# A change to a kernel

A Trainium2 kernel in raw Bass. Each change is traced through the code before it is run; then its result is given, and at the end why.

## The inputs

From the reference program:

~~~python
kernel_name = 'mk_gnn_preln_d2_gnn_r8_747c07'
~~~

The reference program's inputs, by name, type and shape:

~~~text
x: float32 [12500, 64]
src: int32 [200000]
dst: int32 [200000]
edge_attr_64: float32 [200000, 64]
L0_gnn_W_l: float32 [64, 256]
L0_gnn_b_l: float32 [256]
L0_gnn_W_r: float32 [64, 256]
L0_gnn_b_r: float32 [256]
L0_gnn_W_e: float32 [64, 256]
L0_gnn_att: float32 [4, 64]
L0_gnn_bias: float32 [64]
L0_gnn_gamma: float32 [64]
L0_gnn_beta: float32 [64]
L1_gnn_w_l: float32 [64, 64]
L1_gnn_w_r: float32 [64, 64]
L1_gnn_b: float32 [64]
~~~

## The kernel

This version passes the check below. Parts that the changes do not touch are left out, as marked.

~~~python
import numpy as np
N, E, F, H = 12500, 200000, 64, 4
NB = 98
NP = NB * 128
NT = 1563
NS = 1664
G = 128
NIT = NS // G
NHALF = NS // 16
WC = 66
MC = H * WC
AC = 329
CH = NS * 128 // 32
BIGNEG = -1.0e30
def build(nc, x, src_t, dst_t, dfirst, ea, w_l, b_l, w_r, b_r, w_e, rep, bias, v_l, v_r, cst, trow, out):
    import concourse.bass as bass
    from concourse import mybir
    f32, bf16, i32 = mybir.dt.float32, mybir.dt.bfloat16, mybir.dt.int32
    ALU, ACT, AX = mybir.AluOpType, mybir.ActivationFunctionType, mybir.AxisListType
    ds = bass.ds
    V, A, P, Q, S = nc.vector, nc.scalar, nc.tensor, nc.gpsimd, nc.sync
    def sb(name, shape, dt=f32):
        return nc.alloc_sbuf_tensor(name, shape, dt).ap()
    def dram(name, shape, dt=f32):
        return nc.dram_tensor(name, shape, dt, kind="Internal").ap()
    BIG = sb("BIG", [128, 26000 + NS * 4])
    AL = sb("AL", [128, NS * 4])
    LM = BIG[:, 26000:26000 + NS * 4]
    X0, SCR = BIG[:, 0:NB * F], BIG[:, NB * F:2 * NB * F]
    def tab(k):
        return BIG[:, 12560 + k * NS:12560 + (k + 1) * NS]
    X = AL[:, 0:NB * F]
    C = sb("C", [128, 128 + 128 + 13 + 2])
    ident, iota, sidx, padm = C[:, 0:128], C[:, 128:256], C[:, 256:269], C[:, 269:270]
    pidx = C[:, 270:271]
    R = sb("R", [128, 16, AC])
# ... lines 37 to 40 left out
    Wb = BIG[0:1, 32070:32070 + 2 * MC].rearrange("p (t c) -> p t c", c=MC)
    a8 = sb("a8", [128, MC])
    REP = sb("REP", [128, 256 + 192])
    Wl2 = sb("Wl2", [128, 2, F])
    allone = sb("allone", [128, 128])
    ones = allone[0:1, :]
    ZR = sb("ZR", [128, 4096])
    zall = ZR[:, 0:2048].rearrange("p (s t f) -> p s t f", t=2, f=F)
    zring = ZR.rearrange("p (s t f) -> p s t f", t=2, f=F)
    zo = Rf[:, 528:1040].rearrange("p (t c) -> p t c", c=256)
    tmp = sb("tmp", [128, MC])
    oh = ZR[:, 2048:4096].rearrange("p (q s n) -> p q s n", q=4, n=128)
    mS = sb("mS", [128, 4, 16], i32)
    mR = sb("mR", [128, 4, 16])
    alq = sb("alq", [128, 2, 64])
    lmS = sb("lmS", [128, 4, 64])
    sm = sb("sm", [128, 17, NB])
    bT = sm.rearrange("p k b -> p (k b)")[0:1, 0:NS].bitcast(i32)
    sc2 = sb("sc2", [128, 3])
# ... lines 60 to 65 left out
    PS = nc.alloc_psum_tensor("PS", [128, 8, 512], f32).ap()
    hD = dram("hD", [NP, F])
    h2D = dram("h2D", [NP, F])
    keyD = dram("keyD", [1, NS * 128 + 2])
    metaS = dram("metaS", [NHALF + 2, 128, 16], i32)
    metaR = dram("metaR", [NHALF + 2, 128, 16])
    relF = dram("relF", [128, NS])
    relD = dram("relD", [NHALF + 1, 16 * 128], bf16)
    tabD = dram("tabD", [3, NS], i32)
    zD = dram("zD", [NS // 4, 128, 8 * F])
    lmD = dram("lmD", [128, (NHALF + 2) * 64])
    class Tick:
        def __init__(self, name):
            self.s, self.n = nc.alloc_semaphore(name), 0
        def on(self, ins, k=1):
            ins.then_inc(self.s, k)
            self.n += k
            return ins
        def wait(self, *engines):
            for e in engines:
                e.wait_ge(self.s, self.n)
    class Flow:
        def __init__(self, name):
            self.s, self.n, self.eng = nc.alloc_semaphore(name), 0, None
        def take(self, eng, k=1):
            assert self.eng in (None, eng)
            self.eng = eng
            self.n += k
            eng.wait_ge(self.s, self.n)
        def close(self):
            if self.n:
                self.eng.wait_ge(self.s, self.n).then_inc(self.s, -self.n)
            self.n, self.eng = 0, None
    def take1(eng, sem):
        eng.wait_ge(sem, 1).then_inc(sem, -1)
    def close(*flows):
        for f in flows:
            f.close()
    sv, sa, sp, sg = Tick("sv"), Tick("sa"), Tick("sp"), Tick("sg")
    nsem = [0]
    def dsem():
        nsem[0] += 1
        return Tick(f"d{nsem[0]}")
    def dma(eng, o, i, t):
        t.on(eng.dma_start(o, i), 16)
    def v(ins):
        sv.on(ins)
        sv.wait(V)
    def barrier():
        nc.all_engine_barrier()
    def bc(ap, shape):
        return ap.to_broadcast(shape)
    dW, dC, dX, dT = dsem(), dsem(), dsem(), dsem()
    X03, X3 = (t.rearrange("p (b f) -> p b f", f=F) for t in (X0, X))
    dF = tab(7)[0:1, 0:NT].bitcast(i32)
    dma(A, dF, dfirst, dT)
    TR = tab(8)[0:1, 0:NT]
    dma(S, TR, trow, dT)
    dma(A, C, cst, dC)
    dT.wait(S)
    dma(S, X03, x.rearrange("(b p) f -> p b f", p=128), dX)
    def by_head(t, rows):
        return t[rows, :].rearrange("p (h c) -> p h c", c=WC)
# ... lines 129 to 135 left out
    sg.on(Q.memset(Wr, 0.0))
    sg.wait(S)
    for t in range(2):
        dma(S, Wr4[64 * t:64 * t + 64, t, :, 0:F], w_r.rearrange("k (h f) -> k h f", f=F), dW)
# ... lines 140 to 144 left out
    ONE = tab(1)[:, 0:NT]
# ... lines 146 to 148 left out
    pad = zall[0:1, 0, 0, 0:1]
    sg.on(Q.memset(pad, -5.0))
    dK = dsem()
    sg.wait(S)
    dma(S, keyD[:, 0:1], pad, dK)
    dma(S, keyD[:, NS * 128 + 1:NS * 128 + 2], pad, dK)
    TB, CMP = tab(0), tab(6)[:, 0:NT]
    dT.wait(V)
    dC.wait(V, P)
    prow, fbi = tab(9)[0:1, 0:NT], tab(10)[0:1, 0:NT].bitcast(i32)
    v(V.tensor_scalar(fbi, dF, 7, None, ALU.arith_shift_right))
    v(V.tensor_copy(prow, fbi))
    v(V.tensor_tensor(prow, prow, TR, ALU.add))
    v(V.memset(prow[:, 0:1], 0.0))
    sv.wait(P)
    sg.wait(P)
    for c in range(4):
        w = min(512, NT - 512 * c)
        sp.on(P.matmul(PS[:, c, 0:w], ones, prow[:, 512 * c:512 * c + w], start=True, stop=True))
    sp.wait(A)
    for c in range(4):
        w = min(512, NT - 512 * c)
        sa.on(A.copy(TB[:, 512 * c:512 * c + w], PS[:, c, 0:w]))
    sa.wait(V)
    sg.wait(V)
    cnt, bst, b128, eoff, bcl = (sm[:, i, 0:13] for i in range(11, 16))
    for k in range(13):
        v(V.scalar_tensor_tensor(CMP, TB[:, 0:NT], sidx[:, k:k + 1], ONE, ALU.is_le, ALU.mult, accum_out=cnt[:, k:k + 1]))
    v(V.tensor_scalar(cnt, cnt, -1.0, None, ALU.add))
# ... lines 178 to 181 left out
    tI = sb("tI", [128, 3, 13], i32)
    v(V.tensor_copy(tI[:, 0, :], cnt))
    v(V.tensor_copy(tI[:, 1, :], bcl))
    v(V.tensor_copy(tI[:, 2, :], eoff))
    sv.wait(Q, S)
    dG, dB = dsem(), dsem()
    dI = tab(2).bitcast(i32).rearrange("p (k e) -> p k e", e=128)
    sI = tab(3).bitcast(i32).rearrange("p (k e) -> p k e", e=128)
    for k in range(13):
        for o, t in ((dI, dst_t), (sI, src_t)):
            dG.on(Q.indirect_dma_start(o[:, k, :], None, t,
                                       bass.IndirectOffsetOnAxis(tI[:, 0, k:k + 1], 0)), 16)
    with nc.allow_non_contiguous_dma(reason="two small tables, once"):
        for r in range(2):
            dma(S, tabD[r, :].rearrange("(k p) -> p k", p=128), tI[:, 1 + r, :], dB)
    dB.wait(S)
    halves = slice(0, NB // 2), slice(NB // 2, NB)
    def squared(to, frm):
        sv.wait(A)
        sa.on(A.activation(to, frm, ACT.Square))
        return sa.n
    def layernorm_relu(xin, hout, s3, t0, to, t):
        mean, var, rstd = sm[:, t0, :], sm[:, t0 + 1, :], sm[:, t0 + 2, :]
        to, full, there = to.rearrange("(b p) f -> p b f", p=128), [128, NB // 2, F], []
        for b in halves:
            v(V.tensor_reduce(mean[:, b], xin[:, b], AX.X, ALU.add))
            v(V.tensor_scalar(mean[:, b], mean[:, b], 1.0 / F, None, ALU.mult))
            v(V.tensor_tensor(hout[:, b], xin[:, b], bc(mean[:, b].unsqueeze(2), full), ALU.subtract))
            there.append(squared(s3[:, b], hout[:, b]))
        for k, b in enumerate(halves):
            V.wait_ge(sa.s, there[k])
            v(V.tensor_reduce(var[:, b], s3[:, b], AX.X, ALU.add))
            v(V.tensor_scalar(var[:, b], var[:, b], 1.0 / F, 1e-5, ALU.mult, ALU.add))
            sv.wait(A)
            sa.on(A.activation(var[:, b], var[:, b], ACT.Sqrt))
            there[k] = sa.n
        for k, b in enumerate(halves):
            V.wait_ge(sa.s, there[k])
            v(V.reciprocal(rstd[:, b], var[:, b]))
            v(V.scalar_tensor_tensor(hout[:, b], hout[:, b], 0.0, bc(rstd[:, b].unsqueeze(2), full), ALU.max, ALU.mult))
            sv.wait(S)
            dma(S, to[:, b], hout[:, b], t)
    dX.wait(V)
    H0 = AL[:, 0:NB * F]
    H03 = H0.rearrange("p (b f) -> p b f", f=F)
    dH = dsem()
    layernorm_relu(X03, H03, SCR.rearrange("p (b f) -> p b f", f=F), 8, hD, dH)
    dG.wait(V)
    RELf, SF, DFf, V1, V2 = tab(4), tab(5), tab(6), tab(7), tab(8)
    REL, DF = (t.rearrange("p (k e) -> p k e", e=128) for t in (RELf, DFf))
    v(V.tensor_copy(SF, tab(3).bitcast(i32)))
    v(V.tensor_copy(DFf, tab(2).bitcast(i32)))
    for k in range(13):
        sv.on(V.tensor_scalar(REL[:, k, :], DF[:, k, :], b128[:, k:k + 1], None, ALU.subtract))
    sv.wait(V, P)
    RB = BIG[:, 31200:31200 + NS // 2].bitcast(bf16)
    v(V.tensor_copy(RB, RELf))
    sv.wait(S)
    tI3, slot = sb("tI3", [128, 13], i32), sm[:, 6, 0:13]
    v(V.tensor_scalar(tI3, tI[:, 0, :], 127, None, ALU.bitwise_and))
    v(V.tensor_copy(slot, tI3))
    v(V.tensor_scalar(slot, slot, float(F), None, ALU.mult))
    v(V.tensor_copy(tI3, slot))
    sv.wait(S)
    with nc.allow_non_contiguous_dma(reason="a small table, once"):
        dma(S, tabD[2, :].rearrange("(k p) -> p k", p=128), tI3, dB)
    dM = dsem()
    dma(S, relD[0:NHALF].rearrange("(k a) (b e) -> (a b) k e", a=8, e=128), RB.rearrange("p (k e) -> p k e", e=128), dM)
    dma(S, relD[NHALF:NHALF + 1].rearrange("a (b e) -> (a b) e", e=128), RB[0:16, 0:128], dM)
    v(V.tensor_scalar(V1, RELf, 0.0, None, ALU.is_ge))
    v(V.scalar_tensor_tensor(V2, RELf, 127.0, V1, ALU.is_le, ALU.mult))
    v(V.scalar_tensor_tensor(V1, DFf, 1.0, V2, ALU.add, ALU.mult))
    v(V.tensor_scalar(V2, V1, -1.0, None, ALU.add))
    sv.wait(S)
    dma(S, keyD[:, 1:1 + NS * 128].rearrange("o (k p e) -> (o p) k e", p=128, e=128),
        V2.rearrange("p (k e) -> p k e", e=128), dK)
    MR, MS = tab(9), tab(10).bitcast(i32)
    for which, frm, to in ((0, RELf, MR), (1, SF, MS)):
        for k in range(13):
            bk = which * 4 + k // 4
            sp.on(P.transpose(PS[:, bk, (k % 4) * 128:(k % 4) * 128 + 128], frm[:, k * 128:k * 128 + 128], ident))
        sp.wait(V)
        for q in range(4):
            w = min(512, NS - 512 * q)
            sv.on(V.tensor_copy(to[:, 512 * q:512 * q + w], PS[:, which * 4 + q, 0:w]))
    sv.wait(S)
    MR3 = MR.rearrange("p (a c) -> p a c", c=16)
    dma(S, relF, MR, dM)
    dma(S, metaR[0:NHALF].rearrange("a p c -> p a c"), MR3, dM)
    dma(S, metaR[NHALF:NHALF + 2].rearrange("a p c -> p a c"), MR3[:, 0:2, :], dM)
    MS3 = MS.rearrange("p (a c) -> p a c", c=16)
    dma(S, metaS[0:NHALF].rearrange("a p c -> p a c"), MS3, dM)
    dma(S, metaS[NHALF:NHALF + 2].rearrange("a p c -> p a c"), MS3[:, 0:2, :], dM)
    dW.wait(V, P)
    sg.wait(V)
    lin = sm[:, 5, 0:4]
    prod = tmp[:, 0:256].rearrange("p (h f) -> p h f", f=F)
    attv = REP[:, 0:256].rearrange("p (h f) -> p h f", f=F)
    def extend(w4, n):
        v(V.tensor_tensor(prod[n], w4[:, :, 0:F], attv[n], ALU.mult))
        v(V.tensor_reduce(lin[n], prod[n], AX.X, ALU.add))
        v(V.tensor_scalar(w4[:, :, 64], lin[n], 0.2, None, ALU.mult))
        v(V.tensor_scalar(w4[:, :, 65], lin[n], -0.2, None, ALU.mult))
# ... lines 285 to 293 left out
    sv.wait(S)
    dB.wait(S)
    dma(S, bT, tabD[0:1, :], dB)
    barrier()
    sp.on(P.matmul(PS[:, 0, 0:MC], ones, Wb[:, 0, :], start=True, stop=True))
    sp.wait(V)
    v(V.tensor_copy(tmp, PS[:, 0, 0:MC]))
    sv.wait(P, S)
    dM.wait(S)
    dK.wait(S)
    D, dD = BIG[:, 25998:25998 + CH + 2], dsem()
    kf = keyD[0, :]
    for h in range(4):
        dma(S, D[h:128:4, :], bass.AP(kf.tensor, 0, [[CH, 32], [1, CH + 2]]), dD)
    z4 = zo.rearrange("p t (u c) -> p (t u) c", c=128)
    at = {}
    for p in range(NB // 2 + 1):
# ... lines 311 to 319 left out
        if p >= 1:
            p -= 1
            P.wait_ge(sa.s, at["copy", p])
            for b in (2 * p, 2 * p + 1):
                if b >= 6:
                    P.wait_ge(sv.s, at["out", b - 6])
                m = PS[:, 2 + b % 6, 0:MC]
# ... lines 327 to 330 left out
                at["out", b] = sv.n
    dB.wait(S, V, P)
    dH.wait(S, Q)
    barrier()
    def sems(name, n):
        return [nc.alloc_semaphore(f"{name}{i}") for i in range(n)]
    def flows(name, n):
        return [Flow(f"{name}{i}") for i in range(n)]
    NQ = G // 4
    hs = sems("hs", 16)
    assert [q.num for q in hs] == list(range(hs[0].num, hs[0].num + 16))
    es, st, ms, mr, mb, mf = flows("es", 8), flows("st", 8), flows("ms", 4), flows("mr", 4), flows("mb", 2), flows("mf", 2)
    gf, t_rdy, zo_rdy, oh_rdy, m_rdy, free1, wt_rdy, go, fin = flows("p1_", 9)
    for k in (0, 8):
        Q.inc_swdge_sem(hs[k:k + 8], [64] * 8, mode="add")
# ... lines 346 to 349 left out
    def load_src(row, slot):
        S.dma_start(mS[:, slot, :], metaS[row, :, :].rearrange("a p c -> (a p) c")).then_inc(ms[slot].s, 16)
    msf = Flow("msf")
    S.sem_inc(msf.s, 2)
    for half in range(2):
        load_src(ds(half, 1), half)
    barrier()
    def load_rel_turned(row, p):
        S.dma_start(rB[:, p, :, :].rearrange("p s e -> p (s e)"),
                    relD[row, :].rearrange("a c -> (a c)").partition_broadcast(128)).then_inc(mb[p].s, 16)
    TAKE1 = [2, 1, 0] + [1] * 29
    def scores_of(p):
        return PS[:, 2 + 2 * (p % 3):4 + 2 * (p % 3), 0:MC]
    class Table:
        made = {}
        def __init__(self, eng, tab, i, name, top, span=G, some=16):
            self.eng, self.tab, self.i, self.top, self.span, self.some = eng, tab, i, top, span, some
            if name not in self.made:
                self.made[name] = [eng.alloc_register(f"{name}{j}") for j in range(16)]
            self.regs = self.made[name]
        def __call__(self, j):
            if j % self.some == 0:
                r = j % 16
                self.eng.load(self.regs[r:r + self.some], self.tab[0:1, ds(self.i * self.span + j, self.some)])
            return self.eng.snap(self.regs[j % 16], min_val=0, max_val=self.top)
    def ahead(eng, ap):
        eng.lower_ap(ap)
        return ap
    def load_rel(row, slot):
        S.dma_start(mR[:, slot, :], metaR[row, :, :].rearrange("a p c -> (a p) c")).then_inc(mr[slot].s, 16)
    iota_ps = PS[:, 7, 384:512]
    def onehots(q):
        k = q % 4
        return V.tensor_tensor(oh[:, q % 4, :, :], bc(iota_ps.unsqueeze(1), [128, 4, 128]),
                               bc(mR[:, (q // 4) % 4, 4 * k:4 * k + 4].unsqueeze(2), [128, 4, 128]), ALU.is_equal)
    def onehots_turned(q):
        p = (q // 4) % 2
        if q % 4 == 0:
            mb[p].take(V, 16)
        k = q % 4
        return V.tensor_scalar(ohT[:, q % 2, :, :], rB[:, p, 4 * k:4 * k + 4, :], pidx, None, ALU.is_equal)
    load_rel_turned(ds(0, 1), 0)
# ... lines 392 to 394 left out
    def load_edges():
        with S.Fori(0, NS // 64) as i:
            et = Table(S, tabD[1:2, :], i, "e", NT * 128 - 128, 64)
            for j in range(64):
                half = j // 16
                if j % 16 == 4:
                    msf.take(S)
                    load_src(ds(i * 4 + half + 2, 1), (half + 2) % 4)
                if j % 16 == 8:
                    mf[(half + 1) % 2].take(S)
                    load_rel_turned(ds(i * 4 + half + 1, 1), (half + 1) % 2)
                if j % 4 == 0:
                    st[(j // 4) % 8].take(S, 16)
                    S.sem_inc(gf.s, 1)
                S.dma_start(zring[:, j % 32, 1, :], ea[ds(et(j), 128), :]).then_inc(es[(j // 4) % 8].s, 16)
            close(*st, *mf, msf)
    def gather_sources():
        with Q.Fori(0, NS // 64):
            for j in range(64):
                q = j // 4
                if j % 16 == 0:
                    Q.inc_swdge_sem(hs[q:q + 4], [64] * 4, mode="sub")
                    Q.sem_inc(go.s, 1)
                    ms[j // 16].take(Q, 16)
                if j % 4 == 0:
                    gf.take(Q)
                Q.indirect_dma_start(zring[:, j % 32, 0, :], None, hD,
                                     bass.IndirectOffsetOnAxis(mS[:, j // 16, j % 16:j % 16 + 1], 0)
                                     ).then_inc(hs[q], 16)
            close(*ms, gf)
    def score_products():
        with P.Fori(0, NS // 64) as i:
            pt = Table(P, bT, i, "pb", NB - 1, 64)
            def turn(p):
                for j in (2 * p, 2 * p + 1):
                    if j % 16 == 0:
                        take1(P, go.s)
                    if j % 4 == 0:
                        P.wait_ge(hs[j // 4], 64)
                        es[(j // 4) % 8].take(P, 64)
                    ins = P.transpose(PS[:, p % 2, (j % 2) * 128:(j % 2) * 128 + 128],
                                      zring[:, j % 32, :, :].rearrange("p t f -> p (t f)"), ident)
                ins.then_inc(t_rdy.s, 1)
            def products(p):
                if TAKE1[p]:
                    free1.take(P, TAKE1[p])
                zo_rdy.take(P)
                for j in (2 * p, 2 * p + 1):
                    xr = ahead(P, BIG[:, ds(pt(j) * MC, MC)])
                    if j % 4 == 0:
                        oh_rdy.take(P)
                    m = scores_of(p)[:, j % 2, :]
                    P.matmul(m, zo[:, p % 2, (j % 2) * 128:(j % 2) * 128 + 128], Wz, start=True, stop=False)
                    ins = P.matmul(m, ohT[:, (j // 4) % 2, j % 4, :], xr, start=False, stop=True)
                ins.then_inc(m_rdy.s, 1)
            turn(0)
            for p in range(32):
                if p + 1 < 32:
                    turn(p + 1)
                products(p)
            close(*es, oh_rdy, free1, zo_rdy)
    def keep_turned():
        with A.Fori(0, NS // 32) as i:
            for p in range(16):
                t_rdy.take(A)
                A.copy(zo[:, p % 2, :], PS[:, p % 2, 0:256]).then_inc(zo_rdy.s, 1)
                if p % 2 == 1:
                    q = p // 2
                    A.dma_start(zD[ds(i * 8 + q, 1), :, :].rearrange("a p c -> (a p) c"),
                                zring[:, 4 * q:4 * q + 4, :, :].rearrange("p s t f -> p (s t f)")
                                ).then_inc(st[q].s, 16)
            close(t_rdy)
    def scores():
        def weighted(p):
            m = scores_of(p)
            return V.scalar_tensor_tensor(m, m, 0.0, bc(a8.unsqueeze(1), [128, 2, MC]), ALU.max, ALU.mult)
        def summed(p):
            return V.tensor_reduce(alq[:, (p // 8) % 2, 8 * (p % 8):8 * (p % 8) + 8].rearrange("p (s h) -> p s h", h=H),
                                   scores_of(p).rearrange("p s (h c) -> p s h c", c=WC), AX.X, ALU.add)
        with V.Fori(0, NS // 64) as i:
            for p in range(32):
                m_rdy.take(V)
                weighted(p).then_inc(wt_rdy.s, 1)
                if p % 2 == 1:
                    onehots_turned(p // 2 + 2).then_inc(oh_rdy.s, 1)
                if p % 8 == 6:
                    V.sem_inc(mf[(p // 8) % 2].s, 1)
                if p % 8 == 7:
                    V.sem_inc(msf.s, 1)
                if p % 8 == 5 and p > 8:
                    V.tensor_copy(AL[:, ds(i * 256 + 64 * (p // 8 - 1), 64)], alq[:, (p // 8 - 1) % 2, :])
                if p > 0:
                    wt_rdy.take(V)
                    summed(p - 1).then_inc(free1.s, 1)
            wt_rdy.take(V)
            summed(31).then_inc(free1.s, 1)
            V.drain().then_inc(fin.s, 1)
            fin.take(V)
            V.tensor_copy(AL[:, ds(i * 256 + 192, 64)], alq[:, 1, :])
            close(*mb, m_rdy, wt_rdy, fin)
    load_edges()
# ... lines 496 to 500 left out
    for q in st + ms[0:2]:
        S.wait_ge(q.s, 16)
    stored = nc.alloc_semaphore("stored")
    S.sem_inc(stored, 1)
    Fl, AT = BIG[:, 6660:6660 + CH + 1], BIG[:, 13320:13320 + CH]
    AL4 = AL.rearrange("p (j c h) -> p c j h", c=52, h=4)
    CP = BIG[:, 0:CH]
    v(V.tensor_copy(CP.rearrange("p (c j h) -> p c j h", j=32, h=4), AL4))
    sv.wait(P)
    def move(q, o, i):
        if q % 2:
            sa.on(A.copy(o, i))
        else:
            sv.on(V.tensor_copy(o, i))
    marks = []
    for q in range(13):
# ... lines 517 to 520 left out
        for r in range(4):
            sp.on(P.transpose(PS[:, q % 4, r * 128:r * 128 + 128], CP[:, (4 * q + r) * 128:(4 * q + r) * 128 + 128], ident))
        sp.wait(A if q % 2 else V)
        move(q, AT[:, q * 512:q * 512 + 512], PS[:, q % 4, :])
        marks.append((sv.n, sa.n))
    dD.wait(V)
    V.wait_ge(stored, 1)
    v(V.tensor_tensor(Fl, D[:, 1:CH + 2], D[:, 0:CH + 1], ALU.not_equal))
    v(V.tensor_scalar(Fl, Fl, BIGNEG, None, ALU.mult))
    sa.wait(V)
    B = D[:, 0:CH]
    ini = sc2[:, 0:1]
    row = zall.rearrange("p s a f -> p (s a f)")
    eR, fR, cR = row[0:1, 0:128], row[0:1, 128:256], row[0:1, 256:384]
    def segmented_max(out, data, flags, backwards):
        def d(ap):
            return ap[:, ::-1] if backwards else ap
# ... lines 538 to 561 left out
    FWD = AL
# ... lines 563 to 576 left out
    for q in range(26):
        frm, to = (FWD, LM4) if q < 13 else (AT, AL4)
# ... lines 579 to 589 left out
        for r in range(4):
            c = 4 * k + r
            sp.on(P.transpose(PS[:, q % 4, r * 128:r * 128 + 128], frm[:, c * 128:c * 128 + 128], ident))
        sp.wait(A if q % 2 else V)
        move(q, to[:, 4 * k:4 * k + 4, :, :], PS[:, q % 4, :].rearrange("p (c j h) -> p c j h", c=4, h=4))
        marks.append((sv.n, sa.n))
# ... lines 596 to 600 left out
    o2_rdy, hx, hz, x_rdy, px_rdy, ag_rdy, rbf, hbf, c2_acc, lm_st, mrf = flows("p2_", 11)
    def load_maxima(at, slot):
        S.dma_start(lmS[:, slot, :], lmD[:, ds(at, 64)]).then_inc(ml[slot].s, 16)
    S.sem_inc(mrf.s, 2)
    S.sem_inc(hbf.s, 4)
# ... lines 606 to 608 left out
    load_rel(ds(0, 1), 0)
    load_rel(ds(1, 1), 1)
# ... lines 611 to 616 left out
    v(V.memset(BIG[:, 29100:32300], 0.0))
    sg.wait(V)
    L2 = NS // 2
    def rows2(q):
        return R[:, 4 * (q % 4):4 * (q % 4) + 4, :]
    def onehot2(s):
        return V.tensor_tensor(oh[:, (s // 4) % 4, s % 4, :], iota_ps,
                               bc(mR[:, (s // 16) % 4, s % 16:s % 16 + 1], [128, 128]), ALU.is_equal)
# ... lines 625 to 629 left out
    def load_quads():
        with S.Fori(0, NS // L2) as i:
            for q in range(L2 // 4):
                half, k = q // 4, q % 4
                if k == 1:
                    mrf.take(S)
                    load_rel(ds(i * (L2 // 16) + half + 2, 1), (half + 2) % 4)
                    load_maxima((i * (L2 // 16) + half + 2) * 64, (half + 2) % 4)
                hbf.take(S)
                S.dma_start(hb[:, k, :, :, :].rearrange("p s t f -> p (s t f)"),
                            zD[ds(i * (L2 // 4) + q, 1), :, :].rearrange("a p c -> (a p) c")).then_inc(hq[k].s, 16)
            close(mrf, hbf)
    def last_head():
# ... lines 643 to 660 left out
    def first_heads():
        with Q.Fori(0, NS // L2):
            for q in range(L2 // 4):
                hx.take(Q)
                hz.take(Q)
                r = rows2(q)
                Q.tensor_tensor(r[:, :, 0:192].rearrange("p s (h f) -> p s h f", f=F),
                                bc(hb[:, q % 4, :, 0, :].unsqueeze(2), [128, 4, 3, F]),
                                bc(r[:, :, 256:259].unsqueeze(3), [128, 4, 3, F]), ALU.mult).then_inc(px_rdy.s, 1)
            close(hx, hz)
    def sums2():
        with P.Fori(0, NS // L2):
            for j in range(L2):
                if j % 4 == 0:
                    x_rdy.take(P)
                    px_rdy.take(P)
                    P.sem_inc(hbf.s, 1)
                o2_rdy.take(P)
                P.matmul(PS[:, j % 7, 0:AC], oh[:, (j // 4) % 4, j % 4, :], rows2(j // 4)[:, j % 4, :],
                         start=True, stop=True).then_inc(ag_rdy.s, 1)
            close(x_rdy, px_rdy, o2_rdy)
    def adds2():
        with V.Fori(0, NS // L2) as i:
            vt = Table(V, bT, i, "wb", NB - 1, L2, 4)
            for j in range(L2):
# ... lines 686 to 691 left out
                if s % 16 == 0:
                    mr[(s // 16) % 4].take(V, 16)
                onehot2(s % L2).then_inc(o2_rdy.s, 1)
                if j % 16 == 15:
                    V.sem_inc(mrf.s, 1)
# ... lines 697 to 702 left out
    for half in range(2):
        S.wait_ge(ml[half].s, 16)
    V.wait_ge(mr[1].s, 16)
    barrier()
    ACC = BIG[:, 0:NB * AC].rearrange("p (b c) -> p b c", c=AC)
    es3 = ACC[:, :, 265:329]
    den, Mx, ct = ACC[:, :, 256:260], ACC[:, :, 260:264], ACC[:, :, 264]
    SM = sm
    ac1 = SM[:, 1, :]
    def sm4(k):
        return SM[:, k:k + 4, :].rearrange("p k b -> p (k b)").rearrange("p (b h) -> p b h", h=4)
# ... lines 714 to 719 left out
    GB = 7
    NG = NB // GB
# ... lines 722 to 725 left out
    def self_loop_inputs(g):
        t, bs = g % 2, slice(g * GB, (g + 1) * GB)
        if g >= 2:
            S.wait_ge(sp.s, at["turn", (g - 1) * GB - 1])
            V.wait_ge(sp.s, at["turn", (g - 1) * GB - 1])
        dma(S, zg[:, t, :, 0:F], hDv[:, bs, :], dZ[t])
        sv.on(V.tensor_tensor(zg[:, t, :, F:128], es3[:, bs, :], bc(rc[:, bs].unsqueeze(2), [128, GB, F]), ALU.mult))
        at["in", g] = sv.n, dZ[t].n
# ... lines 734 to 736 left out
    sg.on(Q.memset(Wbd, 0.0))
    sg.wait(Q)
    for u in range(GB):
        dma(Q, Wbd[5 * u:5 * u + 4, u * F:(u + 1) * F], b_l.rearrange("(h f) -> h f", f=F), dWb)
# ... lines 741 to 801 left out
    def own_inputs(g):
        t = g % 2
        if g >= 2:
            S.wait_ge(sg.s, at["own", (g - 1) * GB - 1])
        dma(S, zg[:, t, :, 0:F], hDv[:, g * GB:(g + 1) * GB, :], dZ[t])
        at["in", g] = dZ[t].n
# ... lines 808 to 810 left out
    for b in range(NB + 3):
        if b < NB:
# ... lines 813 to 832 left out
            v(V.tensor_tensor(a4, a4, bc(ow[:, b, :].unsqueeze(2), [128, H, F]), ALU.mult))
            V.wait_ge(sg.s, at["own", b])
            sv.on(V.tensor_tensor(a, a, hw[:, b % 8].rearrange("p h f -> p (h f)"), ALU.add))
            at["agg", b] = sv.n
# ... lines 837 to 875 left out
        Q.inc_swdge_sem(g1[k:k + 8], [64] * 8, mode="add")
    gf, o3_rdy, a3_rdy, c3_acc, go3, i3f, i3_rdy, r3f, r3_rdy = flows("p3_", 9)
    S.sem_inc(gf.s, 7)
    S.sem_inc(c3_acc.s, 1)
    barrier()
    sg.wait(S)
    for w, frm in ((0, v_l), (1, v_r)):
        for t in range(2):
# ... lines 884 to 889 left out
    part, mu, sc = Rf[:, 0:2 * F].rearrange("p (k f) -> p k f", f=F), Rf[:, 2 * F:3 * F], Rf[:, 3 * F:4 * F]
    def total(t3, to, scale, there=(0, 0)):
        for k, b in enumerate(halves):
            V.wait_ge(sa.s, there[k])
            v(V.tensor_reduce(part[:, k], t3[:, b].rearrange("p b f -> p f b"), AX.X, ALU.add))
            sv.wait(P)
            sp.on(P.matmul(PS[:, 0, 0:F], allone, part[:, k], start=k == 0, stop=k == 1))
        sp.wait(V)
        v(V.tensor_scalar(to, PS[:, 0, 0:F], scale, None, ALU.mult))
    def whole(ap, n=NB):
        return bc(ap.unsqueeze(1), [128, n, F])
# ... lines 901 to 924 left out
    rel3, dR = zall.rearrange("p s a f -> p (s a f)")[:, 0:NS], dsem()
    sp.wait(S)
    dma(S, rel3, relF, dR)
    dR.wait(A)
    v(V.reciprocal(sc, sc))
    v(V.tensor_tensor(sc, sc, gam, ALU.mult))
    v(V.tensor_tensor(YC3, YC3, whole(sc), ALU.mult))
    v(V.tensor_tensor(YC3, YC3, whole(bet), ALU.add))
    dX.wait(V)
    v(V.scalar_tensor_tensor(X3, YC3, 0.0, X3, ALU.max, ALU.add))
    dH2 = dsem()
# ... lines 936 to 939 left out
    layernorm_relu(X3, H23, SQ3, 8, h2D, dH2)
    dB.wait(V)
    sg.wait(V)
    dH2.wait(Q)
    sv.wait(Q)
    sa.wait(A)
    for half in range(4):
        A.copy(mS[:, half, :], sT[:, 16 * half:16 * half + 16]).then_inc(i3_rdy.s, 1)
        A.copy(mR[:, half, :], rel3[:, 16 * half:16 * half + 16]).then_inc(r3_rdy.s, 1)
    at = {}
    sv.wait(P)
# ... lines 951 to 973 left out
    def tables3():
        with A.Fori(0, NS // 64 - 1) as i:
            for half in range(4):
                i3f.take(A)
                A.copy(mS[:, half, :], sT[:, ds(i * 64 + 64 + 16 * half, 16)]).then_inc(i3_rdy.s, 1)
                r3f.take(A)
                A.copy(mR[:, half, :], rel3[:, ds(i * 64 + 64 + 16 * half, 16)]).then_inc(r3_rdy.s, 1)
            close(i3f, r3f)
        r3f.take(A)
        A.copy(mR[:, 0, :], rel3[:, 0:16]).then_inc(r3_rdy.s, 1)
    def gathers3():
        def some(n):
# ... lines 986 to 1002 left out
    def bank3(q):
        return PS[:, q % 4, 0:4 * F].rearrange("p (s f) -> p s f", f=F)
# ... lines 1005 to 1018 left out
    def adds3():
# ... lines 1020 to 1023 left out
        with V.Fori(0, NS // 64) as i:
            vt = Table(V, bT3, i, "ub", NB - 1, 64)
            for q in range(16):
# ... lines 1027 to 1029 left out
                for k in range(4):
                    c3_acc.take(V)
                    V.tensor_tensor(to[k], to[k], bank3(q)[:, k, :], ALU.add).then_inc(c3_acc.s, 1)
                    if k == 0:
                        if (q + 2) % 4 == 0:
# ... lines 1035 to 1076 left out
def kernel(**inputs):
# ... lines 1078 to 1083 left out
    arrays = {
# ... lines 1085 to 1091 left out
        "rep": np.tile(np.concatenate([a["L0_gnn_att"].reshape(-1), a["L0_gnn_gamma"], a["L0_gnn_beta"],
# ... lines 1093 to 1097 left out
    arrays["cst"] = np.concatenate([np.eye(128), np.tile(p[None, :], (128, 1)), p[:, None] + 128 * np.arange(13)[None, :],
                                    (p < N - (NB - 1) * 128)[:, None], p[:, None]], axis=1).astype(np.float32)
# ... lines 1100 to 1102 left out
    aps = [nc.dram_tensor(k, t.shape, mybir.dt.from_np(t.dtype), kind="ExternalInput").ap() for k, t in arrays.items()]
    out = nc.dram_tensor("out", (NP, F), mybir.dt.float32, kind="ExternalOutput").ap()
# ... lines 1105 to 1108 left out
~~~

## The check

Each version is built for the chip and then run in the instruction-level simulator with its race detector on. The run must end, and the outputs must be finite and agree with the reference within bounds. A version can fail by a data race, a semaphore race, a deadlock, NaN or inf, wrong values, a read of memory that it has not written, or a refusal by the build. The simulator fills memory that was never written with NaN and refuses most reads of bytes that still belong to an earlier tile.

## Change 1, to the kernel above

~~~diff
--- before.py
+++ after.py
@@ -28,11 +28,13 @@
     LM = BIG[:, 26000:26000 + NS * 4]
     X0, SCR = BIG[:, 0:NB * F], BIG[:, NB * F:2 * NB * F]
     def tab(k):
-        return BIG[:, 12560 + k * NS:12560 + (k + 1) * NS]
+        return BIG[:, 2 * NB * F + 16 + k * NS:2 * NB * F + 16 + (k + 1) * NS]
     X = AL[:, 0:NB * F]
-    C = sb("C", [128, 128 + 128 + 13 + 2])
+    C = sb("C", [128, 128 + 128 + 13 + 2 + 13])
     ident, iota, sidx, padm = C[:, 0:128], C[:, 128:256], C[:, 256:269], C[:, 269:270]
-    pidx = C[:, 270:271]
+    pidx, below = C[:, 270:271], C[:, 271:284]
+    ring2 = BIG[:, NB * MC:NB * MC + 4096].rearrange("p (s t f) -> p s t f", t=2, f=F)
+    sT1 = BIG[:, NB * MC + 4096:NB * MC + 4096 + NS + 64].bitcast(i32)
     R = sb("R", [128, 16, AC])
     Rf = R.rearrange("p s c -> p (s c)")
     Wr = Rf[:, 0:2 * MC].rearrange("p (t c) -> p t c", c=MC)
@@ -67,9 +69,7 @@
     hD = dram("hD", [NP, F])
     h2D = dram("h2D", [NP, F])
     keyD = dram("keyD", [1, NS * 128 + 2])
-    metaS = dram("metaS", [NHALF + 2, 128, 16], i32)
-    metaR = dram("metaR", [NHALF + 2, 128, 16])
-    relF = dram("relF", [128, NS])
+    relF = dram("relF", [128, NS + 32])
     relD = dram("relD", [NHALF + 1, 16 * 128], bf16)
     tabD = dram("tabD", [3, NS], i32)
     zD = dram("zD", [NS // 4, 128, 8 * F])
@@ -117,13 +117,11 @@
         return ap.to_broadcast(shape)
     dW, dC, dX, dT = dsem(), dsem(), dsem(), dsem()
     X03, X3 = (t.rearrange("p (b f) -> p b f", f=F) for t in (X0, X))
-    dF = tab(7)[0:1, 0:NT].bitcast(i32)
+    dF, TR = tab(0)[0:1, 0:NT].bitcast(i32), tab(1)[0:1, 0:NT]
     dma(A, dF, dfirst, dT)
-    TR = tab(8)[0:1, 0:NT]
     dma(S, TR, trow, dT)
     dma(A, C, cst, dC)
-    dT.wait(S)
-    dma(S, X03, x.rearrange("(b p) f -> p b f", p=128), dX)
+    dma(A, X03, x.rearrange("(b p) f -> p b f", p=128), dX)
     def by_head(t, rows):
         return t[rows, :].rearrange("p (h c) -> p h c", c=WC)
     Wz4 = by_head(Wz, slice(0, 128))
@@ -142,58 +140,62 @@
     for h in range(H):
         dma(S, Wl2[(h % 2) * 64:(h % 2) * 64 + 64, h // 2, :], w_l[:, h * F:(h + 1) * F], dW)
     sg.on(Q.memset(allone, 1.0))
-    ONE = tab(1)[:, 0:NT]
+    ONE = tab(5)[:, 0:225]
     sg.on(Q.memset(ONE, 1.0))
     sg.on(Q.memset(a84[:, :, 64:65], 1.0))
     sg.on(Q.memset(a84[:, :, 65:66], -1.0))
-    pad = zall[0:1, 0, 0, 0:1]
+    sg.on(Q.memset(sT1[:, NS:NS + 64], 0))
+    pad = sc2[0:1, 2:3]
     sg.on(Q.memset(pad, -5.0))
     dK = dsem()
     sg.wait(S)
     dma(S, keyD[:, 0:1], pad, dK)
     dma(S, keyD[:, NS * 128 + 1:NS * 128 + 2], pad, dK)
-    TB, CMP = tab(0), tab(6)[:, 0:NT]
+    CMP = tab(4)[:, 0:225]
     dT.wait(V)
-    dC.wait(V, P)
-    prow, fbi = tab(9)[0:1, 0:NT], tab(10)[0:1, 0:NT].bitcast(i32)
+    dC.wait(V, P, A)
+    prow, fbi = tab(3)[0:1, 0:NT], tab(2)[0:1, 0:NT].bitcast(i32)
     v(V.tensor_scalar(fbi, dF, 7, None, ALU.arith_shift_right))
-    v(V.tensor_copy(prow, fbi))
-    v(V.tensor_tensor(prow, prow, TR, ALU.add))
+    v(V.tensor_tensor(prow, fbi, TR, ALU.add))
     v(V.memset(prow[:, 0:1], 0.0))
     sv.wait(P)
     sg.wait(P)
+    TB = PS[:, 0:4, :].rearrange("p k c -> p (k c)")
     for c in range(4):
         w = min(512, NT - 512 * c)
-        sp.on(P.matmul(PS[:, c, 0:w], ones, prow[:, 512 * c:512 * c + w], start=True, stop=True))
-    sp.wait(A)
-    for c in range(4):
-        w = min(512, NT - 512 * c)
-        sa.on(A.copy(TB[:, 512 * c:512 * c + w], PS[:, c, 0:w]))
-    sa.wait(V)
+        sp.on(P.matmul(TB[:, 512 * c:512 * c + w], ones, prow[:, 512 * c:512 * c + w], start=True, stop=True))
+    sp.wait(V)
     sg.wait(V)
     cnt, bst, b128, eoff, bcl = (sm[:, i, 0:13] for i in range(11, 16))
     for k in range(13):
-        v(V.scalar_tensor_tensor(CMP, TB[:, 0:NT], sidx[:, k:k + 1], ONE, ALU.is_le, ALU.mult, accum_out=cnt[:, k:k + 1]))
-    v(V.tensor_scalar(cnt, cnt, -1.0, None, ALU.add))
+        lo, hi = max(0, 128 * k - 97), min(NT, 128 * k + 128)
+        sv.on(V.scalar_tensor_tensor(CMP[:, 0:hi - lo], TB[:, lo:hi], sidx[:, k:k + 1], ONE[:, 0:hi - lo],
+                                     ALU.is_le, ALU.mult, accum_out=cnt[:, k:k + 1]))
+        sv.wait(V)
+    v(V.tensor_tensor(cnt, cnt, below, ALU.add))
+    tI, tI3, slot = sb("tI", [128, 3, 13], i32), sb("tI3", [128, 13], i32), sm[:, 6, 0:13]
+    v(V.tensor_copy(tI[:, 0, :], cnt))
+    sv.wait(Q)
+    dGs, dG, dB = dsem(), dsem(), dsem()
+    sI = tab(6).bitcast(i32).rearrange("p (k e) -> p k e", e=128)
+    dI = tab(7).bitcast(i32).rearrange("p (k e) -> p k e", e=128)
+    for o, t, d in ((sI, src_t, dGs), (dI, dst_t, dG)):
+        for k in range(13):
+            d.on(Q.indirect_dma_start(o[:, k, :], None, t, bass.IndirectOffsetOnAxis(tI[:, 0, k:k + 1], 0)), 16)
     v(V.tensor_tensor(bst, sidx, cnt, ALU.subtract))
     v(V.tensor_scalar(b128, bst, 128.0, None, ALU.mult))
     v(V.tensor_scalar(bcl, bst, float(NB - 1), None, ALU.min))
     v(V.tensor_scalar(eoff, cnt, 128.0, None, ALU.mult))
-    tI = sb("tI", [128, 3, 13], i32)
-    v(V.tensor_copy(tI[:, 0, :], cnt))
     v(V.tensor_copy(tI[:, 1, :], bcl))
     v(V.tensor_copy(tI[:, 2, :], eoff))
-    sv.wait(Q, S)
-    dG, dB = dsem(), dsem()
-    dI = tab(2).bitcast(i32).rearrange("p (k e) -> p k e", e=128)
-    sI = tab(3).bitcast(i32).rearrange("p (k e) -> p k e", e=128)
-    for k in range(13):
-        for o, t in ((dI, dst_t), (sI, src_t)):
-            dG.on(Q.indirect_dma_start(o[:, k, :], None, t,
-                                       bass.IndirectOffsetOnAxis(tI[:, 0, k:k + 1], 0)), 16)
-    with nc.allow_non_contiguous_dma(reason="two small tables, once"):
-        for r in range(2):
-            dma(S, tabD[r, :].rearrange("(k p) -> p k", p=128), tI[:, 1 + r, :], dB)
+    v(V.tensor_scalar(tI3, tI[:, 0, :], 127, None, ALU.bitwise_and))
+    v(V.tensor_copy(slot, tI3))
+    v(V.tensor_scalar(slot, slot, float(F), None, ALU.mult))
+    v(V.tensor_copy(tI3, slot))
+    sv.wait(S)
+    with nc.allow_non_contiguous_dma(reason="three small tables, once"):
+        for r, t in enumerate((tI[:, 1, :], tI[:, 2, :], tI3)):
+            dma(S, tabD[r, :].rearrange("(k p) -> p k", p=128), t, dB)
     dB.wait(S)
     halves = slice(0, NB // 2), slice(NB // 2, NB)
     def squared(to, frm):
@@ -226,52 +228,22 @@
     H03 = H0.rearrange("p (b f) -> p b f", f=F)
     dH = dsem()
     layernorm_relu(X03, H03, SCR.rearrange("p (b f) -> p b f", f=F), 8, hD, dH)
-    dG.wait(V)
-    RELf, SF, DFf, V1, V2 = tab(4), tab(5), tab(6), tab(7), tab(8)
-    REL, DF = (t.rearrange("p (k e) -> p k e", e=128) for t in (RELf, DFf))
-    v(V.tensor_copy(SF, tab(3).bitcast(i32)))
-    v(V.tensor_copy(DFf, tab(2).bitcast(i32)))
+    SF = tab(5)
+    dGs.wait(A)
+    sv.wait(A)
+    sa.on(A.copy(SF, tab(6).bitcast(i32)))
+    sa.wait(P)
     for k in range(13):
-        sv.on(V.tensor_scalar(REL[:, k, :], DF[:, k, :], b128[:, k:k + 1], None, ALU.subtract))
-    sv.wait(V, P)
-    RB = BIG[:, 31200:31200 + NS // 2].bitcast(bf16)
-    v(V.tensor_copy(RB, RELf))
-    sv.wait(S)
-    tI3, slot = sb("tI3", [128, 13], i32), sm[:, 6, 0:13]
-    v(V.tensor_scalar(tI3, tI[:, 0, :], 127, None, ALU.bitwise_and))
-    v(V.tensor_copy(slot, tI3))
-    v(V.tensor_scalar(slot, slot, float(F), None, ALU.mult))
-    v(V.tensor_copy(tI3, slot))
-    sv.wait(S)
-    with nc.allow_non_contiguous_dma(reason="a small table, once"):
-        dma(S, tabD[2, :].rearrange("(k p) -> p k", p=128), tI3, dB)
-    dM = dsem()
-    dma(S, relD[0:NHALF].rearrange("(k a) (b e) -> (a b) k e", a=8, e=128), RB.rearrange("p (k e) -> p k e", e=128), dM)
-    dma(S, relD[NHALF:NHALF + 1].rearrange("a (b e) -> (a b) e", e=128), RB[0:16, 0:128], dM)
-    v(V.tensor_scalar(V1, RELf, 0.0, None, ALU.is_ge))
-    v(V.scalar_tensor_tensor(V2, RELf, 127.0, V1, ALU.is_le, ALU.mult))
-    v(V.scalar_tensor_tensor(V1, DFf, 1.0, V2, ALU.add, ALU.mult))
-    v(V.tensor_scalar(V2, V1, -1.0, None, ALU.add))
-    sv.wait(S)
-    dma(S, keyD[:, 1:1 + NS * 128].rearrange("o (k p e) -> (o p) k e", p=128, e=128),
-        V2.rearrange("p (k e) -> p k e", e=128), dK)
-    MR, MS = tab(9), tab(10).bitcast(i32)
-    for which, frm, to in ((0, RELf, MR), (1, SF, MS)):
-        for k in range(13):
-            bk = which * 4 + k // 4
-            sp.on(P.transpose(PS[:, bk, (k % 4) * 128:(k % 4) * 128 + 128], frm[:, k * 128:k * 128 + 128], ident))
-        sp.wait(V)
-        for q in range(4):
-            w = min(512, NS - 512 * q)
-            sv.on(V.tensor_copy(to[:, 512 * q:512 * q + w], PS[:, which * 4 + q, 0:w]))
-    sv.wait(S)
-    MR3 = MR.rearrange("p (a c) -> p a c", c=16)
-    dma(S, relF, MR, dM)
-    dma(S, metaR[0:NHALF].rearrange("a p c -> p a c"), MR3, dM)
-    dma(S, metaR[NHALF:NHALF + 2].rearrange("a p c -> p a c"), MR3[:, 0:2, :], dM)
-    MS3 = MS.rearrange("p (a c) -> p a c", c=16)
-    dma(S, metaS[0:NHALF].rearrange("a p c -> p a c"), MS3, dM)
-    dma(S, metaS[NHALF:NHALF + 2].rearrange("a p c -> p a c"), MS3[:, 0:2, :], dM)
+        sp.on(P.transpose(PS[:, 4 + k // 4, (k % 4) * 128:(k % 4) * 128 + 128], SF[:, k * 128:k * 128 + 128], ident))
+    sp.wait(A)
+    sg.wait(A)
+    for q in range(4):
+        w = min(512, NS - 512 * q)
+        sa.on(A.copy(sT1[:, 512 * q:512 * q + w], PS[:, 4 + q, 0:w]))
+    sa.wait(A, P)
+    i1_rdy = Flow("i1_rdy")
+    for half in range(4):
+        A.copy(mS[:, half, :], sT1[:, 16 * half:16 * half + 16]).then_inc(i1_rdy.s, 1)
     dW.wait(V, P)
     sg.wait(V)
     lin = sm[:, 5, 0:4]
@@ -291,20 +263,41 @@
     v(V.tensor_copy(Wzs, Wz))
     v(V.tensor_tensor(Wzs[0:64, :], Wzs[0:64, :], Wr[0:64, 0, :], ALU.add))
     v(V.tensor_scalar(Wl2, Wl2, 0.25, None, ALU.mult))
+    sv.wait(P)
+    sp.on(P.matmul(PS[:, 4, 0:MC], ones, Wb[:, 0, :], start=True, stop=True))
+    sp.wait(V)
+    v(V.tensor_copy(tmp, PS[:, 4, 0:MC]))
+    dG.wait(V)
+    DFf, RELf, V1, V2, MR = tab(1), tab(2), tab(3), tab(4), tab(6)
+    RB = tab(0)[:, 0:NS // 2].bitcast(bf16)
+    REL, DF = (t.rearrange("p (k e) -> p k e", e=128) for t in (RELf, DFf))
+    v(V.tensor_copy(DFf, tab(7).bitcast(i32)))
+    for k in range(13):
+        sv.on(V.tensor_scalar(REL[:, k, :], DF[:, k, :], b128[:, k:k + 1], None, ALU.subtract))
+    sv.wait(V, P)
+    for k in range(13):
+        sp.on(P.transpose(PS[:, k // 4, (k % 4) * 128:(k % 4) * 128 + 128], RELf[:, k * 128:k * 128 + 128], ident))
+    v(V.tensor_copy(RB, RELf))
     sv.wait(S)
-    dB.wait(S)
+    dM, dRD = dsem(), dsem()
+    dma(S, relD[0:NHALF].rearrange("(k a) (b e) -> (a b) k e", a=8, e=128), RB.rearrange("p (k e) -> p k e", e=128), dRD)
+    dma(S, relD[NHALF:NHALF + 1].rearrange("a (b e) -> (a b) e", e=128), RB[0:16, 0:128], dRD)
+    v(V.tensor_scalar(V1, RELf, 0.0, None, ALU.is_ge))
+    v(V.scalar_tensor_tensor(V2, RELf, 127.0, V1, ALU.is_le, ALU.mult))
+    v(V.scalar_tensor_tensor(V1, DFf, 1.0, V2, ALU.add, ALU.mult))
+    v(V.tensor_scalar(V2, V1, -1.0, None, ALU.add))
+    sv.wait(S)
+    dma(S, keyD[:, 1:1 + NS * 128].rearrange("o (k p e) -> (o p) k e", p=128, e=128),
+        V2.rearrange("p (k e) -> p k e", e=128), dK)
+    sp.wait(V)
+    sa.wait(V)
+    for q in range(4):
+        w = min(512, NS - 512 * q)
+        sv.on(V.tensor_copy(MR[:, 512 * q:512 * q + w], PS[:, q, 0:w]))
+    sv.wait(S, P)
     dma(S, bT, tabD[0:1, :], dB)
-    barrier()
-    sp.on(P.matmul(PS[:, 0, 0:MC], ones, Wb[:, 0, :], start=True, stop=True))
-    sp.wait(V)
-    v(V.tensor_copy(tmp, PS[:, 0, 0:MC]))
-    sv.wait(P, S)
-    dM.wait(S)
-    dK.wait(S)
-    D, dD = BIG[:, 25998:25998 + CH + 2], dsem()
-    kf = keyD[0, :]
-    for h in range(4):
-        dma(S, D[h:128:4, :], bass.AP(kf.tensor, 0, [[CH, 32], [1, CH + 2]]), dD)
+    dma(S, relF[:, 0:NS], MR, dM)
+    dma(S, relF[:, NS:NS + 32], MR[:, 0:32], dM)
     z4 = zo.rearrange("p t (u c) -> p (t u) c", c=128)
     at = {}
     for p in range(NB // 2 + 1):
@@ -323,6 +316,10 @@
             for b in (2 * p, 2 * p + 1):
                 if b >= 6:
                     P.wait_ge(sv.s, at["out", b - 6])
+                if b == NB // 2 - 3:
+                    dM.wait(V)
+                    dK.wait(V)
+                    dRD.wait(V)
                 m = PS[:, 2 + b % 6, 0:MC]
                 sp.on(P.matmul(m, z4[:, p % 4, :], Wr[:, b % 2, :], start=True, stop=True))
                 at["mul", b] = sp.n
@@ -330,16 +327,14 @@
                 sv.on(V.tensor_tensor(BIG[:, b * MC:(b + 1) * MC], m, tmp, ALU.add))
                 at["out", b] = sv.n
     dB.wait(S, V, P)
-    dH.wait(S, Q)
-    barrier()
+    dH.wait(Q)
     def sems(name, n):
         return [nc.alloc_semaphore(f"{name}{i}") for i in range(n)]
     def flows(name, n):
         return [Flow(f"{name}{i}") for i in range(n)]
-    NQ = G // 4
     hs = sems("hs", 16)
     assert [q.num for q in hs] == list(range(hs[0].num, hs[0].num + 16))
-    es, st, ms, mr, mb, mf = flows("es", 8), flows("st", 8), flows("ms", 4), flows("mr", 4), flows("mb", 2), flows("mf", 2)
+    es, st, mr, mb, mf = flows("es", 16), flows("st", 16), flows("mr", 4), flows("mb", 2), flows("mf", 2)
     gf, t_rdy, zo_rdy, oh_rdy, m_rdy, free1, wt_rdy, go, fin = flows("p1_", 9)
     for k in (0, 8):
         Q.inc_swdge_sem(hs[k:k + 8], [64] * 8, mode="add")
@@ -347,13 +342,10 @@
         S.sem_inc(q.s, 16)
     S.sem_inc(mf[1].s, 1)
     S.sem_inc(free1.s, 3)
-    def load_src(row, slot):
-        S.dma_start(mS[:, slot, :], metaS[row, :, :].rearrange("a p c -> (a p) c")).then_inc(ms[slot].s, 16)
-    msf = Flow("msf")
-    S.sem_inc(msf.s, 2)
-    for half in range(2):
-        load_src(ds(half, 1), half)
-    barrier()
+    def zslot(j):
+        return zring[:, j, :, :] if j < 32 else ring2[:, j - 32, :, :]
+    def zquad(q):
+        return zring[:, 4 * q:4 * q + 4, :, :] if q < 8 else ring2[:, 4 * q - 32:4 * q - 28, :, :]
     def load_rel_turned(row, p):
         S.dma_start(rB[:, p, :, :].rearrange("p s e -> p (s e)"),
                     relD[row, :].rearrange("a c -> (a c)").partition_broadcast(128)).then_inc(mb[p].s, 16)
@@ -376,7 +368,7 @@
         eng.lower_ap(ap)
         return ap
     def load_rel(row, slot):
-        S.dma_start(mR[:, slot, :], metaR[row, :, :].rearrange("a p c -> (a p) c")).then_inc(mr[slot].s, 16)
+        S.dma_start(mR[:, slot, :], relF[:, ds(row, 16)]).then_inc(mr[slot].s, 16)
     iota_ps = PS[:, 7, 384:512]
     def onehots(q):
         k = q % 4
@@ -388,6 +380,7 @@
             mb[p].take(V, 16)
         k = q % 4
         return V.tensor_scalar(ohT[:, q % 2, :, :], rB[:, p, 4 * k:4 * k + 4, :], pidx, None, ALU.is_equal)
+    dRD.wait(S)
     load_rel_turned(ds(0, 1), 0)
     for q in range(2):
         onehots_turned(q).then_inc(oh_rdy.s, 1)
@@ -397,31 +390,28 @@
             et = Table(S, tabD[1:2, :], i, "e", NT * 128 - 128, 64)
             for j in range(64):
                 half = j // 16
-                if j % 16 == 4:
-                    msf.take(S)
-                    load_src(ds(i * 4 + half + 2, 1), (half + 2) % 4)
                 if j % 16 == 8:
                     mf[(half + 1) % 2].take(S)
                     load_rel_turned(ds(i * 4 + half + 1, 1), (half + 1) % 2)
                 if j % 4 == 0:
-                    st[(j // 4) % 8].take(S, 16)
+                    st[j // 4].take(S, 16)
                     S.sem_inc(gf.s, 1)
-                S.dma_start(zring[:, j % 32, 1, :], ea[ds(et(j), 128), :]).then_inc(es[(j // 4) % 8].s, 16)
-            close(*st, *mf, msf)
+                S.dma_start(zslot(j)[:, 1, :], ea[ds(et(j), 128), :]).then_inc(es[j // 4].s, 16)
+            close(*st, *mf)
     def gather_sources():
         with Q.Fori(0, NS // 64):
             for j in range(64):
                 q = j // 4
                 if j % 16 == 0:
+                    i1_rdy.take(Q)
                     Q.inc_swdge_sem(hs[q:q + 4], [64] * 4, mode="sub")
                     Q.sem_inc(go.s, 1)
-                    ms[j // 16].take(Q, 16)
                 if j % 4 == 0:
                     gf.take(Q)
-                Q.indirect_dma_start(zring[:, j % 32, 0, :], None, hD,
+                Q.indirect_dma_start(zslot(j)[:, 0, :], None, hD,
                                      bass.IndirectOffsetOnAxis(mS[:, j // 16, j % 16:j % 16 + 1], 0)
                                      ).then_inc(hs[q], 16)
-            close(*ms, gf)
+            close(i1_rdy, gf)
     def score_products():
         with P.Fori(0, NS // 64) as i:
             pt = Table(P, bT, i, "pb", NB - 1, 64)
@@ -431,9 +421,9 @@
                         take1(P, go.s)
                     if j % 4 == 0:
                         P.wait_ge(hs[j // 4], 64)
-                        es[(j // 4) % 8].take(P, 64)
+                        es[j // 4].take(P, 64)
                     ins = P.transpose(PS[:, p % 2, (j % 2) * 128:(j % 2) * 128 + 128],
-                                      zring[:, j % 32, :, :].rearrange("p t f -> p (t f)"), ident)
+                                      zslot(j).rearrange("p t f -> p (t f)"), ident)
                 ins.then_inc(t_rdy.s, 1)
             def products(p):
                 if TAKE1[p]:
@@ -454,15 +444,16 @@
                 products(p)
             close(*es, oh_rdy, free1, zo_rdy)
     def keep_turned():
-        with A.Fori(0, NS // 32) as i:
-            for p in range(16):
+        with A.Fori(0, NS // 64) as i:
+            for p in range(32):
                 t_rdy.take(A)
                 A.copy(zo[:, p % 2, :], PS[:, p % 2, 0:256]).then_inc(zo_rdy.s, 1)
+                if p % 8 == 7:
+                    A.copy(mS[:, p // 8, :], sT1[:, ds(i * 64 + 64 + 2 * p - 14, 16)]).then_inc(i1_rdy.s, 1)
                 if p % 2 == 1:
                     q = p // 2
-                    A.dma_start(zD[ds(i * 8 + q, 1), :, :].rearrange("a p c -> (a p) c"),
-                                zring[:, 4 * q:4 * q + 4, :, :].rearrange("p s t f -> p (s t f)")
-                                ).then_inc(st[q].s, 16)
+                    A.dma_start(zD[ds(i * 16 + q, 1), :, :].rearrange("a p c -> (a p) c"),
+                                zquad(q).rearrange("p s t f -> p (s t f)")).then_inc(st[q].s, 16)
             close(t_rdy)
     def scores():
         def weighted(p):
@@ -479,8 +470,6 @@
                     onehots_turned(p // 2 + 2).then_inc(oh_rdy.s, 1)
                 if p % 8 == 6:
                     V.sem_inc(mf[(p // 8) % 2].s, 1)
-                if p % 8 == 7:
-                    V.sem_inc(msf.s, 1)
                 if p % 8 == 5 and p > 8:
                     V.tensor_copy(AL[:, ds(i * 256 + 64 * (p // 8 - 1), 64)], alq[:, (p // 8 - 1) % 2, :])
                 if p > 0:
@@ -492,16 +481,22 @@
             fin.take(V)
             V.tensor_copy(AL[:, ds(i * 256 + 192, 64)], alq[:, 1, :])
             close(*mb, m_rdy, wt_rdy, fin)
+    dM.wait(S)
+    dK.wait(S)
     load_edges()
     gather_sources()
     score_products()
     keep_turned()
     scores()
     barrier()
-    for q in st + ms[0:2]:
+    for q in st:
         S.wait_ge(q.s, 16)
     stored = nc.alloc_semaphore("stored")
     S.sem_inc(stored, 1)
+    D, dD = BIG[:, 25998:25998 + CH + 2], dsem()
+    kf = keyD[0, :]
+    for h in range(4):
+        dma(S, D[h:128:4, :], bass.AP(kf.tensor, 0, [[CH, 32], [1, CH + 2]]), dD)
     Fl, AT = BIG[:, 6660:6660 + CH + 1], BIG[:, 13320:13320 + CH]
     AL4 = AL.rearrange("p (j c h) -> p c j h", c=52, h=4)
     CP = BIG[:, 0:CH]
@@ -606,8 +601,8 @@
     S.sem_inc(rbf.s, 4)
     S.sem_inc(c2_acc.s, 1)
     barrier()
-    load_rel(ds(0, 1), 0)
-    load_rel(ds(1, 1), 1)
+    load_rel(0, 0)
+    load_rel(16, 1)
     dL.wait(S, Q, V)
     load_maxima(0, 0)
     load_maxima(64, 1)
@@ -633,7 +628,7 @@
                 half, k = q // 4, q % 4
                 if k == 1:
                     mrf.take(S)
-                    load_rel(ds(i * (L2 // 16) + half + 2, 1), (half + 2) % 4)
+                    load_rel((i * (L2 // 16) + half + 2) * 16, (half + 2) % 4)
                     load_maxima((i * (L2 // 16) + half + 2) * 64, (half + 2) % 4)
                 hbf.take(S)
                 S.dma_start(hb[:, k, :, :, :].rearrange("p s t f -> p (s t f)"),
@@ -924,7 +919,7 @@
         sa.on(A.copy(sT[:, 512 * q:512 * q + w], PS[:, 4 + q, 0:w]))
     rel3, dR = zall.rearrange("p s a f -> p (s a f)")[:, 0:NS], dsem()
     sp.wait(S)
-    dma(S, rel3, relF, dR)
+    dma(S, rel3, relF[:, 0:NS], dR)
     dR.wait(A)
     v(V.reciprocal(sc, sc))
     v(V.tensor_tensor(sc, sc, gam, ALU.mult))
@@ -1096,7 +1091,8 @@
     }
     p = np.arange(128)
     arrays["cst"] = np.concatenate([np.eye(128), np.tile(p[None, :], (128, 1)), p[:, None] + 128 * np.arange(13)[None, :],
-                                    (p < N - (NB - 1) * 128)[:, None], p[:, None]], axis=1).astype(np.float32)
+                                    (p < N - (NB - 1) * 128)[:, None], p[:, None],
+                                    np.tile(np.maximum(0, 128 * np.arange(13) - 97)[None, :] - 1, (128, 1))], axis=1).astype(np.float32)
     arrays["trow"] = np.arange(NT, dtype=np.float32).reshape(1, NT)
     arrays = {k: np.ascontiguousarray(t) for k, t in arrays.items()}
     nc = bacc.Bacc("TRN2", target_bir_lowering=False, num_devices=1)
~~~

### Trace

1. Hunks in order.
- `tab(k)` is respelled (base 12560 either way). `C` gains 13 columns, `below`. New views `ring2` and `sT1` of BIG.
- `metaS`/`metaR` go; `relF` widens to NS + 32.
- `dF`/`TR` move to tabs 0/1; the x load moves to A.
- `ONE`, `CMP`, `pad`, `prow`, `fbi` move. `TB` becomes PSUM banks 0-3, with 225-wide count windows. Gathers split over `dGs`/`dG`; the three tables merge.
- Source transposes go to banks 4-7, then `sT1`, `mS` and `i1_rdy`; the REL work moves after the weights; two barriers go.
- V waits for dM, dK, dRD at b = 46.
- `es` and `st` grow to 16; `ms` and `msf` go; the loops use `zslot`/`zquad`; `keep_turned` runs 26 trips of 32.
- The D loads move behind the loop. `load_rel` reads `relF`; `rel3` reads its first NS columns; `cst` gains the `below` columns.

2. BIG columns. `tab(7)` ends at 12560 + 8·1664 = 25872, which is NB·MC. `ring2` is 25872-29968, `sT1` 29968-31696, `Wb` starts at 32070, and D is 25998-32656. Do D and `ring2` collide? D is now loaded after the loop `barrier()` and after `for q in st: S.wait_ge(q.s, 16)`, so transposes, gathers, edge loads and zD stores are finished. V reads D after `dD.wait(V)`. No collision.

3. Counting. `prow` lies between t and t + 97, since (12499 >> 7) = 97. For k = 0 the window is 0:128 and `below` is -1. For k = 4 it is 415:640 and `below` is 414. For k = 12 it is 1439:1563 and `below` is 1438. Entries under lo have prow at most 128k - 1 and all count; entries from hi on exceed every slot in the block. The sum equals the old `cnt`. Matmuls write 0:1563 bank by bank (last width 27), so no unwritten word is read.

4. Operands. The count reads one PSUM input, with `ONE` and `sidx` in SBUF; the Trainium skill allows VectorE at most one tensor input from PSUM. Crossing 512 is a plain read; its advanced page says one instruction may read several banks. `prow = fbi + TR` mixes int32 and fp32 inputs, each converted to fp32 at values below 2000. `ONE` is written by Q and covered by `sg.wait(V)`; 225 columns cover the widest window.

5. Tab reuse. `SF` (tab 5) follows `ONE`, with `sv.wait(A)` between. `MR` (tab 6) overwrites the gathered src, read by A; `sa.wait(V)` precedes it. `DFf` overwrites TR, which V finished. `V1` (tab 3) overwrites `prow`, whose matmuls V awaited. `RB` is tab 0. dI is read after `dG.wait(V)`. The gathers read `tI[:, 0, :]`, ordered by `sv.wait(Q)`; later writes go to rows 1 and 2.

6. Does the node output overwrite tabs still being stored? b = 46 writes 12144-12408 and b = 47 writes 12408-12672, the first to touch 12560. V has waited for dM (relF), dK (V2) and dRD (RB) before b = 46's output. P's reads of SF and RELf were awaited through `sp.wait(A)` and `sp.wait(V)`. Closed.

7. PSUM banks. SF transposes use banks 4-7 and A reads after `sp.wait(A)`. The bias matmul into bank 4 comes after `sa.wait(A, P)`. REL transposes into banks 0-3 follow `sv.wait(V, P)`, after the TB reads. V's MR copies follow `sp.wait(V)`, and `sv.wait(S, P)` holds P back before the node loop. No two engines share a bank unordered in the printed lines; lines 311 to 319 are left out.

8. bT covers partition 0 of sm, including `b128`, `lin` and the layernorm rows. It is now loaded before the node loop. All those readers are V operations before `sv.wait(S, P)`, and A's Sqrt results were awaited by V. tabD row 0 was finished by the earlier `dB.wait(S)`; `dB.wait(S, V, P)` guards the readers.

9. `mS` handshake. Four copies before the loop raise `i1_rdy` to 4. Q takes 1, 2, 3, 4 and closes with -4. In trip i, A at p = 7, 15, 23, 31 refills slots 0..3 from i·64 + 64 + 0, 16, 32, 48. For i = 25 the last read ends at 1728, inside `sT1`; columns 1664-1728 come from the Q memset, covered by `sg.wait(A)`. Could A overwrite indices a gather still reads? At p = 7 `t_rdy` follows transposes j = 0..15, which needed hs[0..3] at 64; all gathers using slot 0 had landed. Closed by `P.wait_ge(hs[j // 4], 64)`.

10. `hs` subtraction. Q subtracts hs[q:q + 4] only after `i1_rdy.take(Q)`, which in later trips follows A's take of `t_rdy`, so P has passed its old wait. `go` may rise to 2, but it is incremented in order and taken one by one.

11. Rings. Each st[q] begins at 16 (the line heading that increment is left out), is taken once per trip and closed by -16; the store adds 16, so the next take needs the whole store. es[q] gets four loads of 16 and one take of 64. The next load of that slot waits for st[q], after the transposes. Slot 32 is `ring2[:, 0]`, quad 8 its 0:4, quad 15 its 28:32. zD rows are i·16 + q, up to 25·16 + 15 = 415 of 416.

12. Deadlock? S at j = 8 takes mf[1]'s initial 1. At j = 24 it takes mf[0], which V raises at p = 6 from quads 0-3, already issued. At j = 40 it needs V's p = 14, at j = 56 p = 22, both from earlier slots. Sixteen quads of st slack never block ahead of their stores. It advances.

13. Removed barriers. P's products read BIG after `oh_rdy`, and P's table reads `bT` after `dB.wait`; V raises `oh_rdy` after its outputs on its FIFO queue. `dRD.wait(S)` precedes the first `load_rel_turned`. Q alone needs hD now, by `dH.wait(Q)`; the later reader S lies beyond the loop barrier. `rB` and `ohT` are defined in left-out lines, so their overlap with `Wr` or `zo` is not judged; line 394 is also left out.

14. Phase 2. The last load_rel starts at 105·16 = 1680 and ends at 1696 = NS + 32; columns 1664 on hold MR[:, 0:32], matching the old extra rows. `dM.wait(S)` precedes it. `below` is filled by the 13 added `cst` columns; C grows 52 bytes.

15. Weighing. The riskiest new access is A refilling `mS` under Q's gathers; the hs wait through `t_rdy` closes it. What stays open is only placement in left-out lines. The forecast is a pass.

Verdict before the run: it passes the check (chance of passing: 77 in 100).

### Result

The version passed the check. It also gave the right result on a Trainium2 chip.

## Why change 1 passed

A near version failed with a data race:

~~~text
RaceCondition: Single-core race (core 0)
WRITE(sm) without proper synchronization with prior op READ(sm) which is DVE instruction #31, but this WRITE is only synchronized with DVE instructions through #28. The current op is SDMA packets on HWDGE queue of SP (qSPDynamicHW) engines 0 (#17 on engine 0).
Prior Instruction I-233 : DVE TensorTensor wait:S[sv]>=30 out=[dt.float32@AL_set:[[6656, 128], [1, 3136]]] in=[dt.float32@BIG_set:[[32656, 128], [1, 3136]], dt.float32@sm_set+784:[[1666, 128], [1, 49], [0, 64]]] op=AluOpType.subtract  update:S[sv]++1
[cut]
~~~

From that version to this one (the hunks that bear on the fault; 3 others are left out):

~~~diff
--- before.py
+++ after.py
@@ -198,5 +198,4 @@
             dma(S, tabD[r, :].rearrange("(k p) -> p k", p=128), t, dB)
     dB.wait(S)
-    dma(S, bT, tabD[0:1, :], dB)
     halves = slice(0, NB // 2), slice(NB // 2, NB)
     def squared(to, frm):
@@ -298,4 +296,5 @@
         sv.on(V.tensor_copy(MR[:, 512 * q:512 * q + w], PS[:, q, 0:w]))
     sv.wait(S, P)
+    dma(S, bT, tabD[0:1, :], dB)
     dma(S, relF[:, 0:NS], MR, dM)
     dma(S, relF[:, NS:NS + 32], MR[:, 0:32], dM)
~~~

The easiest place to break is the load of `bT`. `bT` is partition 0 of the flattened `sm`, columns 0 to 1663. That span holds `b128`, `lin` and the layernorm rows, including row 8, the mean. The passing version issues `dma(S, bT, tabD[0:1, :], dB)` after `sv.wait(S, P)`, which follows the `MR` copies. S has by then seen V finish every earlier use of those rows, and V had already awaited A's Sqrt results. `dB.wait(S, V, P)` then guards the readers.

The near version issued the same load right after `dB.wait(S)`, before the layernorm. The message names a WRITE of `sm` on the SP queue against DVE instruction #31, a subtract reading `sm_set+784`. Since 784 = 8 · 98, that is the mean read in `layernorm_relu`. The write was ordered with DVE only through #28. In the original kernel `sv.wait(S)` stood ahead of the `bT` load, after the weight work.

The deciding rule is in the code and the message: a DMA into shared SBUF needs its issuing engine to be ordered, by a wait or a barrier, after the last read of those bytes by another engine's compute.

The trace in hindsight. Step 8 decided it: it saw that `bT` overlies rows V still reads, and closed that with `sv.wait(S, P)`, exactly the placement the near version lacked. One step is false. Step 1 says "two barriers go"; the diff removes three `barrier()` calls: after the `bT` load, after `dH.wait(S, Q)`, and after the `load_src` calls. Step 13 reasons about what orders the work without them, so the slip did not change the outcome. Steps 7, 11 and 13 rested partly on left-out lines (311 to 319, the line heading the `st` increment, the definitions of `rB` and `ohT`); the pass settles these doubts for this run.

To carry over. When a change moves a DMA into a buffer that aliases scratch rows, check that the issuing engine has waited for the last reader of every aliased row, not just for the DMA's source data.
